# A change to a kernel

A Trainium2 kernel in raw Bass. Each change is traced through the code before it is run; then its result is given, and at the end why.

## The inputs

The reference program's inputs, by name, type and shape:

~~~text
x: float32 [4, 56, 56, 128]
L0_conv_ln1_w: float32 [128]
L0_conv_ln1_b: float32 [128]
L0_conv_w_qkv: float32 [128, 384]
L0_conv_b_qkv: float32 [384]
L0_conv_rpb: float32 [4, 49]
L0_conv_w_proj: float32 [128, 128]
L0_conv_b_proj: float32 [128]
L0_conv_ln2_w: float32 [128]
L0_conv_ln2_b: float32 [128]
L0_conv_w_fc1: float32 [128, 512]
L0_conv_b_fc1: float32 [512]
L0_conv_w_fc2: float32 [512, 128]
L0_conv_b_fc2: float32 [128]
L1_attn_Wq: float32 [128, 128]
L1_attn_bq: float32 [128]
L1_attn_Wk: float32 [128, 128]
L1_attn_bk: float32 [128]
L1_attn_Wv: float32 [128, 128]
L1_attn_bv: float32 [128]
L1_ffn_sigma: float32 [16]
L1_ffn_phi: float32 [4096, 16]
L1_ffn_M_u: float32 [4, 3, 128, 128]
L1_ffn_M_phi_plus: float32 [4, 16, 128, 128]
L1_ffn_M_phi_minus: float32 [4, 16, 128, 128]
L1_ffn_log_weights: float32 [4]
L1_ffn_gumbel: float32 [4]
~~~

## The kernel

This version passes the check below. Parts that the changes do not touch are left out, as marked.

~~~python
import concourse.bass as bass
from concourse import mybir
from concourse.alu_op_type import AluOpType as ALU
from contextlib import ExitStack
import numpy as np
F32 = mybir.dt.float32
BF16 = mybir.dt.bfloat16
I32 = mybir.dt.int32
ACT = mybir.ActivationFunctionType
NB, T, C, NH, HD = 4, 3136, 128, 4, 32
G = 98
TB = 112
# ... lines 13 to 16 left out
SC = HD ** -0.5
BIG = 1.0e30
FC, NCH, SLOTS = 28, 28, 784
# ... lines 20 to 22 left out
NT = 49
LEAD = 11
class Chain:
    def __init__(self, sem):
        self.sem, self.n = sem, 0
    def tick(self, ins):
        self.n += 1
        ins.then_inc(self.sem, 1)
class Carver:
    def __init__(self, buf):
        self.buf, self.at = buf, 0
# ... lines 34 to 49 left out
def order_ab():
    first, rest, fill = {}, {}, {}
    def put(at, firsts="", rests="", fills="", n=0, half=0):
# ... lines 53 to 100 left out
    for i, at in enumerate((7, 8, 10, 11, 12, 14)):
# ... lines 102 to 109 left out
        for half in range(2):
# ... lines 111 to 124 left out
        for half in range(2):
# ... lines 126 to 134 left out
    for at, (w, i) in enumerate(SPECTRUM_ORDER):
# ... lines 136 to 163 left out
    for x, at in ((2, 13), (3, 16), (6, 19), (7, 22), (0, 29)):
# ... lines 165 to 168 left out
    for u in range(max(max(first), max(rest), max(fill)) + 1):
# ... lines 170 to 173 left out
        kept = tile((5, "keep"))
        order += tile((3, "inv")) + [x for x in kept if x not in done] + tile((7, "row")) + first.get(u, [])
        order += tile((4, "turn"), (3, "snorm"), (2, "prob"), (6, "out"), (3, "v_load"), (0, "scores"))
# ... lines 177 to 188 left out
def bank_table(order):
    at = {event: i for i, event in enumerate(order)}
# ... lines 191 to 203 left out
class Front:
    def __init__(self, nc, ctx, D, S, chains):
        self.D, self.S = D, S
# ... lines 207 to 209 left out
        sb = lambda name, shape, dt=F32: ctx.enter_context(nc.sbuf_tensor(name, shape, dt))
# ... lines 211 to 230 left out
        self.half = z.part([4])
# ... lines 232 to 261 left out
    def rows(self, g):
# ... lines 263 to 266 left out
    def bank(self, e, k, n, f=0):
        i, free = self.banks[k, n, f]
        if free:
            e.wait_ge(self.S[free[0]], free[1])
        return self.psum[(0, 1, 5, 7)[i]]
# ... lines 272 to 277 left out
    def tensor(self, e):
        S = self.S
        po = self.psum[6]
        for k, n in self.order:
# ... lines 282 to 298 left out
            elif k == "scores":
# ... lines 300 to 305 left out
                at = 448 * i + 64 * x
# ... lines 307 to 323 left out
            elif k == "out":
# ... lines 325 to 330 left out
                for c in range(2):
                    for h in range(NH):
                        at = 256 * c + 32 * h
# ... lines 334 to 391 left out
            elif k == "p_turn":
# ... lines 393 to 395 left out
                for i, (m, wide) in enumerate(halves):
                    for t in range(wide):
                        at = 256 * i + 128 * t
                        ins = e.transpose(p[:, at:at + 128], m[:, t, :], self.ident[:, :])
                ins.then_inc(S["mturn"], 1)
            elif k == "p_vdft":
                c, half = n // 2, n % 2
# ... lines 403 to 411 left out
        S, D, col = self.S, self.D, self.col
# ... lines 413 to 421 left out
    def scalar(self, e):
        S, col = self.S, self.col
        for k, n in self.order:
# ... lines 425 to 439 left out
            elif k == "q_xt":
# ... lines 441 to 443 left out
                e.activation(self.XTq[n % 2], self.filled("q_turn", n)[:, 0:448], ACT.Identity, bias=col[:, 1:2],
                             scale=col[:, 0:1]).then_inc(S["xtq"], 1)
# ... lines 446 to 487 left out
            elif k == "m_xt":
# ... lines 489 to 493 left out
                e.activation(self.XTm, self.filled("m_turn", n)[:, 0:448], ACT.Identity, bias=col[:, 5:6],
                             scale=col[:, 4:5]).then_inc(S["xtm"], 1)
# ... lines 496 to 555 left out
    def vector(self, v):
        S, ch = self.S, self.dve_steps
        for k, n in self.order:
# ... lines 559 to 584 left out
            elif k == "smax":
# ... lines 586 to 592 left out
                for j in range(2):
                    ins = v.tensor_tensor_reduce(
                        out=self.SB[n % 3][:, j, :], in0=self.psum[2 + j][:, 0:140], in1=self.biasN[:, j, :],
                        scale=1.0, scalar=3.0e38, op0=ALU.add, op1=ALU.min,
# ... lines 597 to 643 left out
            elif k == "a_sum":
# ... lines 645 to 648 left out
                v.tensor_tensor(kv[:, 3, :], kv[:, 3, :], p[:, 0:128], ALU.add).then_inc(S["kvs"], 1)
# ... lines 650 to 652 left out
            elif k == "a_add":
                v.wait_ge(S["addkv"], n + 1)
                v.wait_ge(S["app"], n + 1)
                v.tensor_tensor(self.row(n), self.row(n), self.filled("a_apply", n)[0:TB, :], ALU.add).then_inc(S["t2"], 1)
# ... lines 657 to 666 left out
            elif k == "p_sum" and n < 8:
# ... lines 668 to 670 left out
                v.tensor_tensor(self.dif, self.mp, self.mm, ALU.subtract).then_inc(S["mixed"], 1)
                v.wait_ge(S["mixed"], 10 * n + 9)
                v.tensor_tensor(self.mp, self.mp, self.mm, ALU.add).then_inc(S["mixed"], 1)
            elif k == "p_rest":
# ... lines 675 to 678 left out
                v.tensor_tensor(self.mr[:, 0:wide], src[:, 0:wide], self.mo[i][:, 0:wide], ALU.subtract).then_inc(S["rest"], 1)
            elif k == "p_root":
                sg = self.sg
                for i in range(2):
# ... lines 683 to 685 left out
                    v.wait_ge(ch.sem, ch.n)
                    ch.tick(v.reciprocal(sg[:, 3:4], sg[:, 3:4]))
                    v.wait_ge(ch.sem, ch.n)
                    ch.tick(v.tensor_tensor(sg[:, 3:4], sg[:, 3:4], s, ALU.mult))
                    v.wait_ge(ch.sem, ch.n)
                    ch.tick(v.tensor_tensor(r, r, sg[:, 3:4], ALU.add))
                    v.wait_ge(ch.sem, ch.n)
# ... lines 693 to 695 left out
            elif k == "p_cut":
# ... lines 697 to 700 left out
                else:
                    v.wait_ge(ch.sem, ch.n)
                    ch.tick(v.tensor_tensor(self.vf, self.vf, self.vp[i - 1][:, cs], ALU.subtract))
                    v.wait_ge(ch.sem, ch.n)
# ... lines 705 to 709 left out
    def pick(self, v):
        S, ch, w, lg, tm, mk = self.S, self.dve_steps, self.D["wsel"], self.lg, self.tm, self.mk
# ... lines 712 to 714 left out
        v.wait_ge(ch.sem, ch.n)
        ch.tick(v.reduce_max(tm[:, 16:17], z, mybir.AxisListType.X))
        v.wait_ge(ch.sem, ch.n)
        v.tensor_scalar(z, z, tm[:, 16:17], None, ALU.subtract).then_inc(S["pz"], 1)
        v.wait_ge(S["pexp"], 1)
        ch.tick(v.reciprocal(tm[:, 18:19], tm[:, 17:18]))
        v.wait_ge(ch.sem, ch.n)
        ch.tick(v.tensor_scalar(y, y, tm[:, 18:19], None, ALU.mult))
        v.wait_ge(ch.sem, ch.n)
        ch.tick(v.reduce_max(tm[:, 16:17], y, mybir.AxisListType.X))
        v.wait_ge(ch.sem, ch.n)
        ch.tick(v.tensor_scalar(eq, y, tm[:, 16:17], None, ALU.is_ge))
        ch.tick(v.memset(tm[:, 20:21], 1.0))
        for i in range(4):
            v.wait_ge(ch.sem, ch.n)
            ch.tick(v.tensor_tensor(h[:, i:i + 1], eq[:, i:i + 1], tm[:, 20:21], ALU.mult))
            v.wait_ge(ch.sem, ch.n)
            ch.tick(v.tensor_tensor(tm[:, 20:21], tm[:, 20:21], h[:, i:i + 1], ALU.subtract))
        v.wait_ge(ch.sem, ch.n)
        ch.tick(v.tensor_tensor(w[:, 0:4], h, y, ALU.subtract))
        v.wait_ge(ch.sem, ch.n)
        ch.tick(v.tensor_tensor(w[:, 0:4], w[:, 0:4], y, ALU.add))
        ch.tick(v.tensor_scalar(w[:, 8:16], mk[:, 0, :], h[:, 0:1], None, ALU.mult))
        for i in range(1, 4):
            v.wait_ge(ch.sem, ch.n)
            ch.tick(v.scalar_tensor_tensor(w[:, 8:16], mk[:, i, :], h[:, i:i + 1], w[:, 8:16], ALU.mult, ALU.add))
        v.wait_ge(ch.sem, ch.n)
    def mix(self, v, n):
        S, w = self.S, self.D["wsel"]
        c, half, pair = n // 4, n // 2 % 2, n % 2
# ... lines 745 to 759 left out
    def inverse_root(self, q, k, g):
# ... lines 761 to 765 left out
        q.wait_ge(ch.sem, ch.n)
        ins = q.tensor_tensor(rs, rs, self.half[0:TB, :], ALU.pow)
        if k == 0:
            ch.tick(ins)
            q.wait_ge(ch.sem, ch.n)
            ch.tick(q.tensor_tensor(self.nb[g % 2], mv[:, :, 0], rs, ALU.mult))
            q.wait_ge(ch.sem, ch.n)
            ins = q.tensor_scalar(self.nb[g % 2], self.nb[g % 2], -1.0, None, ALU.mult)
        ins.then_inc(self.S[f"rstd{k}"], 1)
    def gpsimd(self, q):
        S, ch = self.S, self.pool_steps
        for k, n in self.order:
# ... lines 778 to 787 left out
            elif k == "setup" and n == 1:
                q.wait_ge(S["d_first"], 16 * 5)
                q.tensor_scalar(self.col[:, 10:11], self.col[:, 2:3], -SC, None, ALU.mult).then_inc(S["cleared"], 1)
# ... lines 791 to 796 left out
            elif k == "snorm":
                q.wait_ge(S["inv"], n + 1)
                if n >= 3:
                    q.wait_ge(S["turn"], n - 2)
                r = self.mx[n % 4][:, 4:6].rearrange("p (j o) -> p j o", o=1).broadcast_to([128, 2, 140])
                if n == 0:
                    q.wait_ge(ch.sem, ch.n)
                q.tensor_tensor(self.inner(self.PN[n % 3]), self.PB[n % 3], r, ALU.mult).then_inc(S["pn"], 1)
            elif k == "q_pre":
# ... lines 806 to 808 left out
                q.tensor_tensor(self.rows(n), self.rows(n), self.rowb[0:TB, 1:2, :].broadcast_to([TB, 4, 128]),
                                ALU.add).then_inc(S["addp"], 1)
            elif k == "m_mid":
                q.wait_ge(S["xnm"], 2 * n + 2)
                q.tensor_tensor(self.rows(n), self.rows(n), self.rowb[0:TB, 2:3, :].broadcast_to([TB, 4, 128]),
                                ALU.add).then_inc(S["addf"], 1)
# ... lines 815 to 827 left out
            elif k == "a_pre":
                q.wait_ge(S["xnc"], 2 * n + 2)
                q.wait_ge(S["kvw"], 2 * (n // NJ) + 2)
                q.tensor_tensor(self.rows(n), self.rows(n), self.kv[0:TB, 4:5, :].broadcast_to([TB, 4, 128]),
                                ALU.add).then_inc(S["addkv"], 1)
            elif k == "p_load":
                q.memset(self.sg, 1.0).then_inc(S["cleared"], 1)
                for par in range(2):
                    q.dma_start(self.D["VbD"][par, :, KF:KT], self.D["c_ar"][par]).then_inc(S["d_ar"], 16)
# ... lines 837 to 854 left out
        S, D = self.S, self.D
# ... lines 856 to 892 left out
    def sync(self, e):
        S, D = self.S, self.D
        for k, n in self.order:
# ... lines 896 to 920 left out
            elif k == "a_add":
                e.wait_ge(S["t2"], n + 1)
                e.dma_start(self.tokens(D["T2"], n), self.rows(n)).then_inc(
# ... lines 924 to 934 left out
            elif k == "p_load":
                e.dma_start(self.lg[:, 0:4], row_of(D["log_w"])).then_inc(S["d_pick"], 16)
                e.dma_start(self.lg[:, 4:8], row_of(D["gumbel"])).then_inc(S["d_pick"], 16)
                e.dma_start(self.mk, D["c_msk"].rearrange("(o i) j -> o i j", o=1).broadcast_to([128, 4, 8])).then_inc(S["d_pick"], 16)
# ... lines 939 to 941 left out
            elif k == "p_fetch":
                c, half = n // 2, n % 2
# ... lines 944 to 967 left out
            elif k == "p_phi":
                e.wait_ge(S["scores"], 3 * NT)
# ... lines 970 to 1023 left out
class Spectrum:
    def __init__(self, D, S, front):
        self.D, self.S, self.f, self.pool_steps = D, S, front, front.pool_steps
# ... lines 1027 to 1033 left out
        self.PO, self.PE = (x[:, at:at + 1024].rearrange("p (k a x) -> p k a x", k=2, a=2) for at in (3624, 4648))
# ... lines 1035 to 1038 left out
        self.rev = w.part([G], G)
# ... lines 1040 to 1048 left out
    def tensor(self, e, k, n):
        S = self.S
        if k == "f_turn":
            w, a = n // 2, n % 2
            if n == 0:
                e.wait_ge(S["lmax"], NB * NT)
                e.wait_ge(S["keep"], NB * NT)
# ... lines 1056 to 1088 left out
    def scalar(self, e, k, n):
        S = self.S
        if k == "f_dft":
# ... lines 1092 to 1099 left out
            e.activation(dst, src, ACT.Copy).then_inc(S["fu"], 1)
# ... lines 1101 to 1112 left out
    def vector(self, v, k, n):
        S = self.S
        if k == "f_turn":
# ... lines 1116 to 1123 left out
            if a == 0:
                v.tensor_tensor(ev[:, 0:2, :], ua[:, 0:2, :], pv, ALU.add)
                v.tensor_tensor(od[:, 0:2, :], ua[:, 0:2, :], pv, ALU.subtract).then_inc(S["evod"], 1)
                return
            v.tensor_tensor(ev[:, 2:4, :], ur[:, 0:2, :], pv, ALU.add)
            v.tensor_tensor(od[:, 2:4, :], pv, ur[:, 0:2, :], ALU.subtract).then_inc(S["evod"], 1)
        elif k == "f_fold":
# ... lines 1131 to 1134 left out
            v.tensor_tensor(self.fold[:, 0, 0], ev[:, 0:2, :], ev[:, 2:4, :], ALU.add)
            v.tensor_tensor(self.fold[:, 0, 1], ev[:, 0:2, :], ev[:, 2:4, :], ALU.subtract)
            v.tensor_tensor(self.fold[:, 1, 0], od[:, 0:2, :], od[:, 2:4, :], ALU.subtract)
            v.tensor_tensor(self.fold[:, 1, 1], od[:, 0:2, :], od[:, 2:4, :], ALU.add).then_inc(S["folded"], 1)
        elif k == "f_rotate":
            v.wait_ge(S["folded"], n + 1)
            for t, z, s1, op in ((self.PO, self.OD[n % 2], 1, ALU.add), (self.PE, self.EV[n % 2], 2, ALU.subtract)):
                v.wait_ge(S["part"], 2 * n + (2 if t is self.PE else 1))
                for x, s in ((1, s1), (0, 0)):
                    for a in range(2):
                        ins = v.scalar_tensor_tensor(z[:, 2 * x + a, :], z[:, a, :], self.spin[:, s, a:a + 1], t[:, x, a, :],
                                                     ALU.mult, op if s == 0 else ALU.subtract)
                ins.then_inc(S["rotated"], 1)
    def sync(self, e, k, n):
        S, D = self.S, self.D
        if k == "f_rev":
# ... lines 1151 to 1157 stand in the diff
            b, mp = n // 2, n % 2
            rows = lambda x: D["Un"][b, 392 * x:392 * x + 392, 256 * mp:256 * mp + 256].rearrange("(a p) x -> p a x", p=G)
            if n == 0:
                e.wait_ge(S["d_un0"], 16 * 11)
                e.wait_ge(S["d_un1"], 16 * 10)
            if n == 6:
                e.wait_ge(S["d_un0"], 16 * (13 if k == "f_early" else 14))
                e.wait_ge(S["d_un1"], 16 * (12 if k == "f_early" else 14))
            if n >= 2:
                e.wait_ge(S["evod"], 2 * (n - 2) + 2)
            if n < 6 or k == "f_early":
                e.dma_start(self.UA[n % 2], rows(0)).then_inc(S[f"d_u{n % 2}"], 16)
            if k == "f_load":
                e.dma_start(self.UR[n % 2], rows(1)).then_inc(S[f"d_u{n % 2}"], 16)
# ... lines 1172 to 1176 left out
SPECTRUM_SIGNALS = "d_once d_u0 d_u1 d_ud0 d_ud1 revmm evod folded part rotated dft fu".split()
# ... lines 1178 to 1180 left out
def load_rows(e, D, S, c):
    if c in (0, 14):
        e.wait_ge(S["d_ud0" if c == 0 else "d_ud1"], 16 * NB)
    if c >= 2:
        e.wait_ge(S["u7"], 2 if c == 2 else c + 1)
    e.dma_start(D["UL1" if c == 1 else "UL"].rearrange("d b s x -> d b (s x)"), D["Ud"][:, :, FC * 8 * c:FC * 8 * c + FC * 8]
                ).then_inc(S["d_once" if c == 1 else "d_ul"], 16)
# ... lines 1188 to 1190 left out
class Filters:
    STAGES = 2 * NCH
    def __init__(self, nc, ctx, D, S, chains):
        self.D, self.S, self.pool_steps = D, S, chains["pool"]
        sb = lambda name, shape, dt=F32: ctx.enter_context(nc.sbuf_tensor(name, shape, dt))
        self.banks = D["banks"]
        self.M = D["zone"][:, :].bitcast(BF16)[0:KT].rearrange("p (a e d) -> p a e d", a=2, e=128)
        self.Gm = sb("Gm", [128, 2, 224, 64])
# ... lines 1199 to 1203 left out
    def order():
        out = [("load", 0, 0), ("load", 1, 0), ("load", 2, 0)] + [("filter", 0, i) for i in range(32)]
        last = Filters.STAGES - 1
        for s in range(last + 1):
            P = s // 4
# ... lines 1209 to 1222 left out
    def slot(self, t):
        at = 512 * (t % (8 if t < 32 else 4))
        return self.banks[:, at:at + 512].rearrange("p (e x) -> p e x", x=256)[:, :, 0:224]
    def tensor(self, e):
        S = self.S
        for k, s, i in self.order():
            P, half, par = s // 4, s // 2 % 2, s % 2
            if k == "filter":
# ... lines 1231 to 1237 left out
                for u in ((t, t + 1) if whole and t % 2 == 0 else () if whole else (t,)):
                    if u >= 8:
                        e.wait_ge(S["gm_dve" if u % 2 else "gm_act"], (u - (4 if u >= 36 else 8)) // 2 + 1)
# ... lines 1241 to 1251 left out
                ins.then_inc(S["gmm"], 1)
            elif k == "sums":
# ... lines 1254 to 1256 left out
                if i == 0:
                    e.wait_ge(S["gm_act"], 16 * (s + 1))
                    e.wait_ge(S["gm_dve"], 16 * (s + 1))
                if s % 4 == 0 and i in (0, 14):
                    e.wait_ge(S["u7"], 2 * P + ch + 2 if s or i else 1)
                if s == 0 and i == 6:
                    e.wait_ge(S["u7"], 2)
                if par == 0 and i % 8 == 0 and s >= 2:
                    e.wait_ge(S["ys"], 4 * (s // 2 - 1) + bk + 1)
# ... lines 1266 to 1271 left out
                ins.then_inc(S["sums"], 1)
    def evict_filter(self, e, s, i):
        t = 32 * s + i
        e.wait_ge(self.S["gmm"], t + 1)
        if s == 1 and i < 2:
            e.wait_ge(self.S["d_ud1"], 64)
        if s >= 2 and i < 2:
            e.wait_ge(self.S["sums"], 28 * (s - 1))
        return self.Gm[:, s % 2, :, 2 * i:2 * i + 2], self.slot(t).rearrange("d e x -> d x e")
    def scalar(self, e):
        S = self.S
        for k, s, i in self.order():
            if k == "filter" and i % 2 == 0:
                dst, src = self.evict_filter(e, s, i)
                e.activation(dst, src, ACT.Copy).then_inc(S["gm_act"], 1)
            elif k == "sums" and s % 2 and i in (7, 15, 23, 27):
                bk, n = i // 8, 2 if i == 27 else 4
                e.wait_ge(S["sums"], 28 * s + i + 1)
                if s >= 2:
                    e.wait_ge(S["d_y"], 64 * (s // 2))
                e.activation(self.YS[:, 4 * bk:4 * bk + n, :].rearrange("p g x -> p (g x)"),
                             self.banks[:, 2048 + 512 * bk:2048 + 512 * bk + 128 * n], ACT.Copy).then_inc(S["ys"], 1)
    def vector(self, v):
        S = self.S
        for k, s, i in self.order():
            if k == "filter" and i % 2:
                dst, src = self.evict_filter(v, s, i)
                v.tensor_copy(dst, src).then_inc(S["gm_dve"], 1)
    def gpsimd(self, q):
        S, D = self.S, self.D
        for k, c, _ in self.order():
            if k != "load":
                continue
            u, u7, w = D["UL1" if c == 1 else "UL"], self.U7[c % 3], D["TW"][c % 2]
            q.wait_ge(S["d_once" if c == 1 else "d_ul"], 32 if c == 1 else 16 * max(c, 1))
            if c >= 3:
                q.wait_ge(S["sums"], 28 * (4 * ((c - 3) // 2) + 3) + 14 * ((c - 3) % 2 + 1))
            q.wait_ge(S[f"d_tw{c % 2}"], 16 * (c // 2 + 1))
            if c:
                q.wait_ge(S["u7"], c + 1)
            for s0, s1 in ((0, 12), (12, FC)) if c == 0 else ((0, FC),):
                self.planes(q, c, u[:, :, s0:s1], u7[:, s0:s1], w[:, :, s0:s1], s1 - s0)
    def planes(self, q, c, u, u7, w, n):
        S, ch = self.S, self.pool_steps
# ... lines 1316 to 1322 left out
        else:
# ... lines 1324 to 1326 left out
            q.wait_ge(ch.sem, ch.n)
            if c == NCH // 2:
                q.tensor_copy(same[:, 0], got[:, 0])
                ch.tick(q.tensor_scalar(same[:, 1], got[:, 1], -1.0, None, ALU.mult))
                q.wait_ge(ch.sem, ch.n)
        R, I, re, im = src[:, :, 1:4, 0], src[:, :, 1:4, 1], a[:, :, :, 0], a[:, :, :, 1]
        q.tensor_tensor(im, I, cc[1], ALU.mult)
        ch.tick(q.tensor_tensor(re, R, cc[0], ALU.mult))
        q.wait_ge(ch.sem, ch.n)
        q.tensor_tensor(spare, R, cc[1], ALU.mult)
        ch.tick(q.tensor_tensor(re, re, im, ALU.add))
        q.wait_ge(ch.sem, ch.n)
        ch.tick(q.tensor_tensor(im, I, cc[2], ALU.mult))
        q.wait_ge(ch.sem, ch.n)
        q.tensor_tensor(im, im, spare, ALU.subtract).then_inc(S["u7"], 1)
    def sync(self, e):
        S, D = self.S, self.D
        for k, c, _ in self.order():
            if k == "v_load":
                if c >= 2:
                    e.wait_ge(S["gmm"], 128 * (c - 1))
                load_spectra(e, D, S, c)
            elif k == "load":
                if c >= 2:
                    e.wait_ge(S["u7"], c)
                    load_twiddles(e, D, S, c)
                if c:
                    load_rows(e, D, S, c)
            elif k == "store":
                e.wait_ge(S["ys"], 4 * c + 4)
                P, half = c // 2, c % 2
                for x in range(4):
                    e.dma_start(D["Yd"][56 * P:56 * P + 56].rearrange("(g s) r h x -> s r g h x", s=4)[x, :, :, half, :],
                                self.YS[32 * x:32 * x + 32, :, :]).then_inc(S["d_y"], 16)
            elif k == "inverse":
                e.wait_ge(S["gmm"], 32 * (Filters.STAGES - 3 + c))
                if c < 2:
# ... lines 1364 to 1400 stand in the diff
        sb = lambda name, shape, dt=F32: ctx.enter_context(nc.sbuf_tensor(name, shape, dt))
        self.psum = D["psum"]
        yl1 = sb("YL1", [G, 8192])
# ... lines 1404 to 1417 stand in the diff
        self.EVT = [t.rearrange("p (a x) -> p a x", a=4) for t in (early, late[:, 0:784])]
        self.ODT = late[:, 784:1960].rearrange("p (i a x) -> p i a x", i=3, a=2)
        self.cos, self.sin, self.neg = (late[:, at:at + 2] for at in (1960, 1962, 1964))
        self.out = D["out"].rearrange("b h w c -> b (h w c)").rearrange("b (j x) -> b j x", x=512)
    def bank(self, kind, t):
        return self.psum[INVERSE_USES.index((kind, t)) % 8][0:G, :]
    def wait_bank(self, e, kind, t):
        i = INVERSE_USES.index((kind, t)) - 8
        if i >= 0:
            k, u = INVERSE_USES[i]
            name, n = {"two": ("half", u + 1), "four": ("gh", 2 * u + 2), "crossed": ("rows", 2 * u + 1),
                       "straight": ("rows", 2 * u + 2), "turn": ("turned", 2 * u + 2)}[k]
            e.wait_ge(self.S[name], n)
    def even(self, e, kind, t):
        n, q = t // 2, t % 2
        p, x, lo = self.bank(kind, t), G * q, 2 if kind == "two" else 0
# ... lines 1434 to 1437 left out
        ins.then_inc(self.S["idft"], 1)
    def odd(self, e, kind, t, blocks):
        n, q = t // 2, t % 2
        p, x, cut = self.bank(kind, t), G * q, t < 2
        for c in range(2):
            table, k, s = {("straight", 0): (2, 1, 1), ("straight", 1): (1, 0, 0),
                           ("crossed", 0): (0, 1, 0), ("crossed", 1): (2, 0, 1)}[kind, c]
            for a in blocks:
                ins = e.matmul(p[:, 256 * c:256 * c + 256], self.ODT[:, table, a, x:x + G], self.BF[n % 2][:, k, s, a],
                               start=a == 0 and (c == 0 or not cut), stop=a == 1 and (c == 1 or not cut))
# ... lines 1448 to 1456 stand in the diff
        e.wait_ge(S["yc"], 1)
        for t in range(2):
            self.even(e, "two", t)
            self.even(e, "four", t)
        e.wait_ge(S["fixed"], 2)
        e.wait_ge(S["ys"], 4 * NCH)
# ... lines 1463 to 1482 stand in the diff
            self.wait_bank(e, "straight", t)
# ... lines 1484 to 1520 stand in the diff
        if t >= 2:
            e.wait_ge(self.S["gh"], 2 * (t - 2) + 2)
        e.activation(self.PB[t % 2][:, :], self.bank("two", t), ACT.Copy).then_inc(self.S["half"], 1)
    def fix(self, e, n):
        e.wait_ge(self.S["bf"], 4 * n + 2)
        for s in range(2):
            e.activation(self.BF[n % 2][0:1, :, s, 0, :], self.YC[n % 2][0:1, :, 4 + s].rearrange("p k q x -> p k (q x)"),
                         ACT.Copy).then_inc(self.S["fixed"], 1)
    def combine(self, v, n, h, k, a0=0, a1=4):
        S = self.S
        yl = self.YL[n % 2][h].rearrange("p (n r h k e) -> p n r h k e", n=8, r=2, h=2, k=2)[:, 2 * a0:2 * a1]
        yc = self.YC[n % 2].rearrange("p k a q (h e) -> p k (a q) h e", h=2)
        hs, op = slice(8 * h + 2 * a0, 8 * h + 2 * a1), (ALU.subtract, ALU.add)[k]
        ins = v.tensor_tensor(yc[:, k, hs], yl[:, :, 0, :, k], yl[:, :, 1, :, 1 - k], op)
        if h == 0:
            self.steps.tick(ins)
            v.wait_ge(self.steps.sem, self.steps.n)
            ins = v.tensor_copy(yc[0:1, k, 0:2], yl[0:1, 0:2, k, :, k])
# ... lines 1539 to 1554 stand in the diff
        self.combine(v, n, 1, 1).then_inc(S["yc"], 1)
    def butterfly(self, v, n, a):
        yc, bf = self.YC[n % 2].rearrange("p k a q x -> p k a (q x)"), self.BF[n % 2]
        plus, minus = yc[:, :, 4 + 2 * a], yc[:, :, 5 + 2 * a]
        if n < 2:
            v.wait_ge(self.S["gmm"], 32 * (Filters.STAGES - 2))
        elif a == 0:
# ... lines 1562 to 1580 stand in the diff
        v.wait_ge(S["idft"], INVERSE_DONE["four", t])
        v.tensor_tensor(gh[:, 0, :], pa, pb[:, :], ALU.add).then_inc(S["gh"], 1)
# ... lines 1583 to 1590 stand in the diff
        ch.tick(v.scalar_tensor_tensor(self.EO[:, 0], crossed, self.sin[:, q:q + 1], gh[:, 0, :], ALU.mult, ALU.add))
        v.wait_ge(ch.sem, ch.n - 1)
        v.scalar_tensor_tensor(sc[:, 1], crossed, self.cos[:, q:q + 1], self.EO[:, 1], ALU.mult, ALU.add).then_inc(S["rows"], 1)
        v.wait_ge(ch.sem, ch.n)
# ... lines 1595 to 1613 stand in the diff
            self.whole(v, t - 1)
            if 2 <= t < 16:
                self.outer(v, t)
            if t < 14:
                n = t // 2 + 1 + t % 2
                if t % 2 and n < 8:
                    self.combine_late(v, n)
                    v.wait_ge(S["yc"], 2 * n + 1)
                    self.butterfly(v, n, 0)
                elif t % 2 == 0:
                    self.combine_early(v, n)
                    self.butterfly(v, n, 1)
    def gpsimd(self, q):
        S = self.S
        q.wait_ge(S["d_t2a"], 64)
        q.wait_ge(S["d_t2b"], 48)
        q.wait_ge(S["d_t2"], 16 * 14)
        q.wait_ge(S["d_t2c"], 112)
        for n in range(7):
            q.wait_ge(S["kept"], 4 * n + 4)
            q.wait_ge(S["turned"], 4 * n + 4)
            self.add_rows(q, n, slice(0, 4))
        for name, count, rows in (("turned", 30, slice(0, 4, 3)), ("kept", 32, slice(1, 2)), ("turned", 32, slice(2, 3))):
# ... lines 1637 to 1654 stand in the diff
    with ExitStack() as ctx:
        names = FRONT_SIGNALS + SPECTRUM_SIGNALS + FILTER_SIGNALS + INVERSE_SIGNALS
        S = {n: ctx.enter_context(nc.semaphore(n)) for n in names}
        chains = {n: Chain(ctx.enter_context(nc.semaphore(f"chain_{n}"))) for n in ("dve", "pool")}
        dr = lambda name, shape, dt=F32: nc.dram_tensor(name, shape, dt, kind="Internal").ap()
        banks = ctx.enter_context(nc.psum_tensor("banks", [128, 8 * 512], F32))
        zone = ctx.enter_context(nc.sbuf_tensor("zone", [128, 16384], F32))
        D = dict(x=x, ln1_w=ln1_w, ln1_b=ln1_b, w_qkv=w_qkv, b_qkv=b_qkv, rpb=rpb, w_proj=w_proj, b_proj=b_proj,
                 ln2_w=ln2_w, ln2_b=ln2_b, w_fc1=w_fc1, b_fc1=b_fc1, w_fc2=w_fc2, b_fc2=b_fc2,
                 Wq=Wq, bq=bq, Wk=Wk, bk=bk, Wv=Wv, bv=bv, sigma=sigma, phi=phi, M_u=M_u, M_pp=M_pp, M_pm=M_pm,
                 log_w=log_w, gumbel=gumbel, c_id=c_id, c_fwd=c_fwd, c_vdft=c_vdft, c_tw=c_tw, c_inv=c_inv,
                 c_ar=c_ar, c_msk=c_msk, c_rev=c_rev, out=out, zone=zone,
# ... lines 1667 to 1669 left out
                 VbD=dr("VbD", [2, 2, KT, NCH, 56], BF16), psum=[banks[:, 512 * i:512 * i + 512] for i in range(8)],
                 wsel=ctx.enter_context(nc.sbuf_tensor("wsel", [128, 24], F32)),
                 IV=[zone[0:G, 0:784], zone[0:G, 8192:10158]],
                 BF=[zone[0:G, at:at + 2048].rearrange("p (k s a x) -> p k s a x", k=2, s=2, a=2) for at in (1024, 10240)],
                 YL0=[zone[0:G, 4096:8192], zone[0:G, 12288:16384]], banks=banks)
        D["V"] = [ctx.enter_context(nc.sbuf_tensor(f"V{i}", [KT, 2, 224], BF16)) for i in range(2)]
        D["TW"] = [ctx.enter_context(nc.sbuf_tensor(f"TW{i}", [128, 3, FC], F32)) for i in range(2)]
        D["UL"] = ctx.enter_context(nc.sbuf_tensor("UL", [128, NB, FC, 8], F32))
# ... lines 1678 to 1702 left out
def tables():
    NP_, J = 1568, 784
    even = np.concatenate([np.arange(0, 784, 4), np.arange(2, 784, 4)])
    odd = np.stack([4 * np.arange(196) + 1, 1 - 4 * np.arange(196)], 1).reshape(392)
    odd[1] = -783
# ... lines 1708 to 1728 left out
    tc, ts = np.cos(th(1.0, slots)), np.sin(th(1.0, slots))
    tci = tc.copy()
    tci[0] = -1.0
    tw = np.stack([tc, ts, tci]).reshape(3, NCH, FC).transpose(1, 0, 2)
    w = np.full(784, 2.0)
# ... lines 1734 to 1739 left out
    pair = 4.0 * np.arange(196)[:, None]
    last = pair.copy()
    last[0, 0] = 784.0
    C1, C2 = wc * np.cos(th(jr, ev)), -wc * np.sin(th(jr, evi))
    OC, OS = 2.0 / NP_ * np.cos(th(jr, pair)), 2.0 / NP_ * np.sin(th(jr, last))
    rows = lambda a: a.reshape(-1, 98, 196).transpose(1, 0, 2).reshape(98, -1)
    inv = np.concatenate([rows(C1), rows(C2), rows(-OC), rows(OC), rows(OS), spin[:, 0], spin[:, 1], spin[:, 2]], 1)
    f = lambda a: np.ascontiguousarray(a, dtype=np.float32)
    return f(fwd), f(vdft), f(tw), f(inv)
def shape_constants():
    fwd, vdft, tw, inv = tables()
    ar = np.zeros((2, 6, NCH, 2, FC, 2), np.float32)
    ar[:, 0:3, :, 0, :, 0] = 1
# ... lines 1753 to 1761 stand in the diff
    import concourse.bacc as _bacc
    from concourse import mybir as _mybir
    from concourse.bass_utils import run_bass_kernel_spmd as _run
    nc = _bacc.Bacc("TRN2", target_bir_lowering=False, num_devices=1)
    arrays, args = {}, []
    consts = shape_constants()
    for name, a in [(n, inputs[n]) for n in _INS] + list(consts.items()):
        a = _np.ascontiguousarray(a)
        arrays[f"in_{name}_dram"] = a
        args.append(nc.dram_tensor(f"in_{name}_dram", a.shape, _mybir.dt.from_np(a.dtype), kind="ExternalInput").ap())
    args.append(nc.dram_tensor("out_0_dram", (4, 56, 56, 128), _mybir.dt.float32, kind="ExternalOutput").ap())
# ... lines 1773 to 1775 left out
~~~

## The check

Each version is built for the chip and then run in the instruction-level simulator with its race detector on. The run must end, and the outputs must be finite and agree with the reference within bounds. A version can fail by a data race, a semaphore race, a deadlock, NaN or inf, wrong values, a read of memory that it has not written, or a refusal by the build. The simulator fills memory that was never written with NaN and refuses most reads of bytes that still belong to an earlier tile.

## Change 1, to the kernel above

~~~diff
--- before.py
+++ after.py
@@ -1151,7 +1151,7 @@
             e.wait_ge(S["d_t2"], 16 * 14)
             e.wait_ge(S["xnu"], 42)
             e.wait_ge(S["pv"], NB * NT)
-            e.dma_start(self.rev[:, :], D["c_rev"]).then_inc(S["d_u0"], 16)
+            e.dma_start(self.rev[:, :], D["c_rev"][:, 0, :]).then_inc(S["d_u0"], 16)
         elif k == "f_tables":
             e.dma_start(self.F, D["c_fwd"]).then_inc(S["d_once"], 16)
         elif k in ("f_load", "f_early"):
@@ -1364,37 +1364,39 @@
                     e.dma_start(D["IV"][c], D["c_inv"][:, (0, 784)[c]:(784, 2750)[c]]).then_inc(S["d_iv"], 16)
                 elif c == 2:
                     e.wait_ge(S["d_y"], 64 * (NCH // 2))
-                    for a in range(4):
-                        load_y(e, D, D["YL0"], a, 0, 0).then_inc(S["d_ylh"], 16)
+                    load_half(e, D, S, 0, 0)
                 else:
                     e.wait_ge(S["d_y"], 64 * (NCH - 2))
                     for a in range(4, 8):
-                        load_y(e, D, D["YL0"], a, 0, 0, 0, (G, G, 70, 70)[a - 4]).then_inc(S["d_yl0"], 16)
+                        load_y(e, D, D["YL0"], a, 0, 0, 0, (G, G, 70, 70)[a - 4]).then_inc(S["d_late0"], 16)
                     e.wait_ge(S["sums"], 28 * (Filters.STAGES - 1))
                     e.dma_start(D["rev"], D["c_rev"]).then_inc(S["d_rev"], 16)
-                    for a in range(8):
-                        load_y(e, D, D["YL1"], a, 0, 1, 0, G if a < 6 else 70).then_inc(S["d_yl1"], 16)
-        e.wait_ge(S["d_ylh"], 64)
+                    load_half(e, D, S, 1, 0)
+        e.wait_ge(S["d_late0"], 64)
         e.wait_ge(S["d_y"], 64 * NCH)
         for a in range(6, 8):
-            load_y(e, D, D["YL0"], a, 0, 0, 70, G).then_inc(S["d_ylh"], 16)
-        for a in range(6, 8):
-            load_y(e, D, D["YL1"], a, 0, 1, 70, G).then_inc(S["d_yl1"], 16)
-FILTER_SIGNALS = "gmm gm_act gm_dve u7 sums ys d_m0 d_m1 d_m2 d_m3 d_v0 d_v1 d_tw0 d_tw1 d_ul d_y d_ylh d_yl0 d_yl1 d_iv d_rev".split()
+            load_y(e, D, D["YL0"], a, 0, 0, 70, G).then_inc(S["d_late0"], 16)
+        load_half(e, D, S, 1, 1)
+FILTER_SIGNALS = "gmm gm_act gm_dve u7 sums ys d_m0 d_m1 d_m2 d_m3 d_v0 d_v1 d_tw0 d_tw1 d_ul d_y d_early0 d_early1 d_late0 d_late1 d_iv d_rev".split()
 def load_y(e, D, yl, a, b, pp, p0=0, p1=G):
     first, step = (G * a, 1) if a < 4 else (392 + 196 * (a // 2 - 2) + a % 2, 2)
     rows = D["Yd"][first + step * p0:first + step * (p1 - 1) + 1:step]
     src = rows.rearrange("s (p r b) h x -> s b p r (h x)", r=2, b=4)[:, b, 2 * pp:2 * pp + 2]
     return e.dma_start(yl[a // 4][p0:p1, 1024 * (a % 4):1024 * (a % 4) + 1024].rearrange("s (p r x) -> s p r x", p=2, r=2), src)
+def load_half(e, D, S, n, h):
+    for a in range(4 * h, 4 * h + 4):
+        load_y(e, D, D[f"YL{n % 2}"], a, n // 2, n % 2).then_inc(S[f"d_{('early', 'late')[h]}{n % 2}"], 16)
 def out_rows(A, n, k):
     b, pp = n // 2, n % 2
     return A[b, 392 * k:392 * k + 392, 256 * pp:256 * pp + 256].rearrange("(a p) x -> p a x", p=G)
 INVERSE_USES = [("two", 0), ("four", 0), ("two", 1), ("four", 1), ("straight", 0), ("crossed", 0), ("straight", 1), ("crossed", 1),
-                ("turn", 0)]
-for _t in range(2, 16):
-    INVERSE_USES += [("two", _t), ("four", _t), ("straight", _t), ("crossed", _t), ("turn", _t - 1)]
-INVERSE_USES.append(("turn", 15))
-INVERSE_DONE = {use: i + 1 for i, use in enumerate([use for use in INVERSE_USES if use[0] != "turn"])}
+                ("two", 2), ("four", 2), ("straight", 2), ("crossed", 2), ("turn", 0)]
+for _t in range(3, 16):
+    INVERSE_USES += [("two", _t), ("four", _t), ("straight", _t), ("crossed", _t), ("turn", _t - 2)]
+INVERSE_USES += [("turn", 14), ("turn", 15)]
+INVERSE_ORDER = ("two0 four0 two1 four1 two2 four2 straight0 crossed0 straight1 crossed1 straight2 crossed2 " + " ".join(
+    f"two{t} four{t} straight{t} crossed{t}" for t in range(3, 16))).split()
+INVERSE_DONE = {use: INVERSE_ORDER.index(use[0] + str(use[1])) + 1 for use in INVERSE_USES if use[0] != "turn"}
 class Inverse:
     def __init__(self, nc, ctx, D, S, chains):
         self.D, self.S, self.steps = D, S, chains["dve"]
@@ -1404,14 +1406,13 @@
         D["YL1"] = [yl1[:, 0:4096], yl1[:, 4096:8192]]
         self.YL = [D["YL0"], D["YL1"]]
         self.YC = [sb("YC0", [G, 2, 8, 2, 128])]
-        D["rev"] = sb("rev2", [G, G])[:, :]
+        D["rev"] = sb("rev2", [G, 2, G])[:, :, :]
         self.YC.append(sb("YC1", [G, 2, 8, 2, 128]))
-        self.RN = [sb(f"RN{i}", [G, 2, 4, 256]) for i in range(2)]
+        self.RN = [sb(f"RN{i}", [G, 2, 4, 256]) for i in range(3)]
         self.PB = [sb(f"PB{i}", [G, 512]) for i in range(2)]
         self.GH = [sb(f"GH{i}", [G, 2, 512]) for i in range(2)]
         self.EO = sb("EO", [G, 2, 512])
-        self.SC = sb("SC", [G, 2, 2, 256])
-        self.DF = [sb(f"DF{i}", [G, 2, 256]) for i in range(2)]
+        self.SC = [sb(f"SC{i}", [G, 2, 2, 256]) for i in range(3)]
         self.NT = [sb(f"NT{i}", [G, 2, 256]) for i in range(2)]
         self.BF = D["BF"]
         early, late = D["IV"]
@@ -1448,9 +1449,10 @@
         return ins
     def turn(self, e, t):
         self.wait_bank(e, "turn", t)
-        e.wait_ge(self.S["tdif"], t + 1)
-        e.matmul(self.bank("turn", t), self.D["rev"], self.DF[t % 2].rearrange("p a x -> p (a x)"), start=True, stop=True
-                 ).then_inc(self.S["tmm"], 1)
+        e.wait_ge(self.S["rows"], 2 * t + 2)
+        for c in range(2):
+            ins = e.matmul(self.bank("turn", t), self.D["rev"][:, c, :], self.SC[t % 3][:, :, c, :], start=c == 0, stop=c == 1)
+        ins.then_inc(self.S["tmm"], 1)
     def tensor(self, e):
         S = self.S
         e.wait_ge(S["d_iv"], 32)
@@ -1463,20 +1465,19 @@
         for t in range(2):
             self.odd(e, "straight", t, (0,))
             self.odd(e, "crossed", t, (0,))
-        e.wait_ge(S["bf"], 4)
-        for t in range(2):
-            self.odd(e, "straight", t, (1,)).then_inc(S["idft"], 1)
-            self.odd(e, "crossed", t, (1,)).then_inc(S["idft"], 1)
-        e.wait_ge(S["d_rev"], 16)
-        self.turn(e, 0)
         for t in range(2, 16):
             n = t // 2
             if t % 2 == 0:
-                e.wait_ge(S["yc"], 2 * n + 2)
+                e.wait_ge(S["yc"], 2 * n + 2 if n > 1 else 2)
             self.wait_bank(e, "two", t)
             self.even(e, "two", t)
             self.wait_bank(e, "four", t)
             self.even(e, "four", t)
+            if t == 2:
+                e.wait_ge(S["bf"], 4)
+                for u in range(2):
+                    self.odd(e, "straight", u, (1,)).then_inc(S["idft"], 1)
+                    self.odd(e, "crossed", u, (1,)).then_inc(S["idft"], 1)
             if t % 2 == 0:
                 e.wait_ge(S["fixed"], 2 * n + 2)
                 e.wait_ge(S["bf"], 4 * n + 4)
@@ -1484,37 +1485,41 @@
             self.odd(e, "straight", t, (0, 1)).then_inc(S["idft"], 1)
             self.wait_bank(e, "crossed", t)
             self.odd(e, "crossed", t, (0, 1)).then_inc(S["idft"], 1)
-            self.turn(e, t - 1)
+            if t == 2:
+                e.wait_ge(S["d_rev"], 16)
+            self.turn(e, t - 2)
+        self.turn(e, 14)
         self.turn(e, 15)
     def scalar(self, e):
         S = self.S
-        self.keep_half(e, 0)
-        self.keep_half(e, 1)
         self.fix(e, 0)
-        for t in range(1, 18):
-            if 2 <= t < 16:
+        for t in range(3):
+            self.keep_half(e, t)
+        self.fix(e, 1)
+        for t in range(1, 19):
+            if 3 <= t < 16:
                 self.keep_half(e, t)
-            if t >= 2:
-                self.turned(e, t - 2)
+            if t >= 3:
+                self.turned(e, t - 3)
             if t <= 16:
                 self.kept(e, t - 1)
-            if t % 2 == 1 and t < 15:
+            if t % 2 == 1 and 3 <= t < 15:
                 self.fix(e, t // 2 + 1)
     def kept(self, e, t):
         S, w, n, q = self.S, self.D["wsel"], t // 2, t % 2
         e.wait_ge(S["tsum"], t + 1)
-        if q == 0 and n >= 2:
-            e.wait_ge(S[f"d_o{n % 2}"], 32 * (n // 2))
+        if q == 0 and n >= 3:
+            e.wait_ge(S[f"d_o{n % 3}"], 32 * (n // 3))
         for k in range(2):
             at = 8 + 4 * k + q
-            e.activation(self.RN[n % 2][:, k, q], self.NT[t % 2][:, k, :], ACT.Copy, scale=w[0:G, at:at + 1]).then_inc(S["kept"], 1)
+            e.activation(self.RN[n % 3][:, k, q], self.NT[t % 2][:, k, :], ACT.Copy, scale=w[0:G, at:at + 1]).then_inc(S["kept"], 1)
     def turned(self, e, t):
         S, w, n, q = self.S, self.D["wsel"], t // 2, t % 2
         p = self.bank("turn", t)
         e.wait_ge(S["tmm"], t + 1)
         for x, k in ((0, 1), (1, 0)):
             at = 8 + 4 * k + 3 - q
-            e.activation(self.RN[n % 2][:, k, 3 - q], p[:, 256 * x:256 * x + 256], ACT.Copy, scale=w[0:G, at:at + 1]
+            e.activation(self.RN[n % 3][:, k, 3 - q], p[:, 256 * x:256 * x + 256], ACT.Copy, scale=w[0:G, at:at + 1]
                          ).then_inc(S["turned"], 1)
     def keep_half(self, e, t):
         e.wait_ge(self.S["idft"], INVERSE_DONE["two", t])
@@ -1539,16 +1544,18 @@
         return ins
     def combine_early(self, v, n):
         S = self.S
+        v.wait_ge(S[f"d_early{n % 2}"], 64 * (n // 2 + 1))
         if n == 0:
-            v.wait_ge(S["d_ylh"], 64)
             v.wait_ge(S["sums"], 28 * (Filters.STAGES - 1))
+        elif n == 1:
+            v.wait_ge(S["sums"], 28 * Filters.STAGES)
         elif n >= 2:
             v.wait_ge(S["idft"], INVERSE_DONE["four", 2 * n - 3])
         self.combine(v, n, 0, 0)
         self.combine(v, n, 0, 1).then_inc(S["yc"], 1)
     def combine_late(self, v, n):
         S = self.S
-        v.wait_ge(S[f"d_yl{n % 2}"], (64 if n % 2 == 0 else 160) + 128 * (n // 2))
+        v.wait_ge(S[f"d_late{n % 2}"], (64 if n % 2 else 96) + 64 * (n // 2))
         if n >= 2:
             v.wait_ge(S["fixed"], 2 * (n - 2) + 2)
         self.combine(v, n, 1, 0)
@@ -1562,19 +1569,18 @@
             v.wait_ge(self.S["idft"], INVERSE_DONE["crossed", 2 * n - 3])
         v.tensor_tensor(bf[:, :, 0, a, :], plus, minus, ALU.add).then_inc(self.S["bf"], 1)
         v.tensor_tensor(bf[:, :, 1, a, :], minus, plus, ALU.subtract).then_inc(self.S["bf"], 1)
-    def first_blocks(self, v):
+    def first_blocks(self, v, a):
         S = self.S
-        v.wait_ge(S["d_yl0"], 64)
-        self.steps.tick(self.combine(v, 0, 1, 0, 0, 2))
-        self.steps.tick(self.combine(v, 0, 1, 1, 0, 2))
+        v.wait_ge(S["d_late0"], (64, 96)[a])
+        self.steps.tick(self.combine(v, 0, 1, 0, 2 * a, 2 * a + 2))
+        ins = self.combine(v, 0, 1, 1, 2 * a, 2 * a + 2)
+        if a == 0:
+            self.steps.tick(ins)
+        else:
+            ins.then_inc(S["yc"], 1)
+            v.wait_ge(S["yc"], 3)
         v.wait_ge(self.steps.sem, self.steps.n)
-        self.butterfly(v, 0, 0)
-        v.wait_ge(S["d_ylh"], 96)
-        self.steps.tick(self.combine(v, 0, 1, 0, 2, 4))
-        self.combine(v, 0, 1, 1, 2, 4).then_inc(S["yc"], 1)
-        v.wait_ge(self.steps.sem, self.steps.n)
-        v.wait_ge(S["yc"], 2)
-        self.butterfly(v, 0, 1)
+        self.butterfly(v, 0, a)
     def outer(self, v, t):
         S, pb, pa, gh = self.S, self.PB[t % 2], self.bank("four", t), self.GH[t % 2]
         v.wait_ge(S["half"], t + 1)
@@ -1583,8 +1589,10 @@
         v.tensor_tensor(gh[:, 1, :], pa, pb[:, :], ALU.subtract).then_inc(S["gh"], 1)
     def whole(self, v, t):
         S, ch, q, gh = self.S, self.steps, t % 2, self.GH[t % 2]
-        sc, straight, crossed = self.SC.rearrange("p a c x -> p a (c x)"), self.bank("straight", t), self.bank("crossed", t)
+        sc, straight, crossed = self.SC[t % 3].rearrange("p a c x -> p a (c x)"), self.bank("straight", t), self.bank("crossed", t)
         v.wait_ge(S["gh"], 2 * t + 2)
+        if t >= 3:
+            v.wait_ge(S["tmm"], t - 2)
         v.wait_ge(S["idft"], INVERSE_DONE["straight", t])
         ch.tick(v.scalar_tensor_tensor(self.EO[:, 1], straight, self.neg[:, q:q + 1], gh[:, 1, :], ALU.mult, ALU.add))
         v.wait_ge(S["idft"], INVERSE_DONE["crossed", t])
@@ -1595,19 +1603,18 @@
         v.scalar_tensor_tensor(sc[:, 0], straight, self.cos[:, q:q + 1], self.EO[:, 0], ALU.mult, ALU.add).then_inc(S["rows"], 1)
         v.wait_ge(S["rows"], 2 * t + 2)
         if t >= 2:
-            v.wait_ge(S["tmm"], t - 1)
             v.wait_ge(S["kept"], 2 * t - 2)
-        v.tensor_tensor(self.DF[t % 2][:, :, :], self.SC[:, :, 0, :], self.SC[:, :, 1, :], ALU.subtract).then_inc(S["tdif"], 1)
-        v.tensor_tensor(self.NT[t % 2][:, :, :], self.SC[:, :, 0, :], self.SC[:, :, 1, :], ALU.add).then_inc(S["tsum"], 1)
+        v.tensor_tensor(self.NT[t % 2][:, :, :], self.SC[t % 3][:, :, 0, :], self.SC[t % 3][:, :, 1, :], ALU.add).then_inc(S["tsum"], 1)
     def vector(self, v):
         S = self.S
         self.combine_early(v, 0)
-        self.first_blocks(v)
+        self.first_blocks(v, 0)
+        self.combine_early(v, 1)
         self.outer(v, 0)
+        self.outer(v, 1)
+        self.first_blocks(v, 1)
         self.combine_late(v, 1)
-        self.outer(v, 1)
-        self.combine_early(v, 1)
-        v.wait_ge(S["yc"], 3)
+        v.wait_ge(S["yc"], 4)
         for a in range(2):
             self.butterfly(v, 1, a)
         for t in range(1, 17):
@@ -1637,18 +1644,22 @@
             q.wait_ge(S["kept"], 30)
             q.wait_ge(S[name], count)
             self.add_rows(q, 7, rows)
-        q.wait_ge(S["d_o0"], 32 * 4)
-        q.wait_ge(S["d_o1"], 32 * 3 + 96)
+        q.wait_ge(S["d_o0"], 32 * 3)
+        q.wait_ge(S["d_o1"], 32 * 2 + 96)
+        q.wait_ge(S["d_o2"], 32 * 2)
     def add_rows(self, q, n, rows):
         for k in range(2):
-            q.dma_start(out_rows(self.out, n, k)[:, rows], self.RN[n % 2][:, k, rows], accum_op=ALU.add).then_inc(self.S[f"d_o{n % 2}"], 16)
+            q.dma_start(out_rows(self.out, n, k)[:, rows], self.RN[n % 3][:, k, rows], accum_op=ALU.add).then_inc(self.S[f"d_o{n % 3}"], 16)
     def sync(self, e):
         S, D = self.S, self.D
-        for n in range(6):
-            e.wait_ge(S["yc"], 2 * n + 2)
-            for a in (4, 5, 6, 7, 0, 1, 2, 3):
-                load_y(e, D, self.YL[n % 2], a, (n + 2) // 2, n % 2).then_inc(S[f"d_yl{n % 2}"], 16)
-INVERSE_SIGNALS = "yc idft half gh bf fixed rows tdif tsum tmm turned kept d_o0 d_o1".split()
+        for n, h, combined in ((2, 0, 1), (2, 1, 3), (3, 0, 2), (3, 1, 4)):
+            e.wait_ge(S["yc"], combined)
+            load_half(e, D, S, n, h)
+        for n in range(4, 8):
+            for h in (1, 0):
+                e.wait_ge(S["yc"], 2 * (n - 2) + 2 - h)
+                load_half(e, D, S, n, h)
+INVERSE_SIGNALS = "yc idft half gh bf fixed rows tsum tmm turned kept d_o0 d_o1 d_o2".split()
 def program(nc, x, ln1_w, ln1_b, w_qkv, b_qkv, rpb, w_proj, b_proj, ln2_w, ln2_b, w_fc1, b_fc1, w_fc2, b_fc2,
             Wq, bq, Wk, bk, Wv, bv, sigma, phi, M_u, M_pp, M_pm, log_w, gumbel,
             c_id, c_fwd, c_vdft, c_tw, c_inv, c_ar, c_msk, c_rev, out):
@@ -1753,9 +1764,10 @@
     ar[:, 0:3, 0, 0, 0, 1] = 1
     ar[0, 3:6, :, 1, :, 0] = 1
     ar[0, 3:6, 0, 1, 0, 1] = 1
+    rev = np.eye(G, dtype=np.float32)[::-1]
     msk = np.array([[1.0 if J < 8 >> i else 0.0 for J in range(8)] for i in range(4)], np.float32)
     return {"c_id": np.eye(128, dtype=np.float32), "c_fwd": fwd, "c_vdft": vdft, "c_tw": tw, "c_inv": inv,
-            "c_ar": ar.reshape(2, 6, NCH, 2, 56).transpose(0, 3, 1, 2, 4), "c_msk": msk, "c_rev": np.eye(G, dtype=np.float32)[::-1]}
+            "c_ar": ar.reshape(2, 6, NCH, 2, 56).transpose(0, 3, 1, 2, 4), "c_msk": msk, "c_rev": np.stack([rev, -rev], 1)}
 _INS = ['x', 'L0_conv_ln1_w', 'L0_conv_ln1_b', 'L0_conv_w_qkv', 'L0_conv_b_qkv', 'L0_conv_rpb', 'L0_conv_w_proj', 'L0_conv_b_proj', 'L0_conv_ln2_w', 'L0_conv_ln2_b', 'L0_conv_w_fc1', 'L0_conv_b_fc1', 'L0_conv_w_fc2', 'L0_conv_b_fc2', 'L1_attn_Wq', 'L1_attn_bq', 'L1_attn_Wk', 'L1_attn_bk', 'L1_attn_Wv', 'L1_attn_bv', 'L1_ffn_sigma', 'L1_ffn_phi', 'L1_ffn_M_u', 'L1_ffn_M_phi_plus', 'L1_ffn_M_phi_minus', 'L1_ffn_log_weights', 'L1_ffn_gumbel']
 def kernel(**inputs):
     import numpy as _np
~~~

### Trace

**Step 1. Hunks in order.**
- `f_rev`: loads `c_rev[:, 0, :]` into the spectrum's `rev`.
- Filters `sync`: `d_ylh/d_yl0/d_yl1` become `d_early0/1` and `d_late0/1`; `load_half` is new.
- `INVERSE_USES` and `INVERSE_DONE`: turns run two trips late; stage 2 evens precede the second blocks of stages 0 and 1.
- Buffers: `rev2` [G,2,G], three `RN`, three `SC`, no `DF`.
- `turn`: two accumulating matmuls from `SC`, no `tdif`.
- Tensor, scalar and vector: reordered; `first_blocks` is split in two.
- `whole`: waits `tmm` before its `SC` writes.
- gpsimd: `d_o0..2`. Inverse `sync`: half loads. `c_rev` is stacked to [98,2,98].

**Step 2. Is `c_rev` used consistently?** The host gives `np.stack([rev, -rev], 1)`, shape [98,2,98]. The spectrum takes plane 0, [98,98]; the inverse takes all of it into `rev2` [98,2,98]. Both match.

**Step 3. Half loads and counts.** Sync issues four late loads (`d_late0` 64), waits 64, then issues two more (96). So 64 can only mean the first four. `first_blocks(0)` waits 64 and reads blocks 4, 5; `first_blocks(1)` waits 96. For n=2, `combine_late` wants 96+64=160; n=4 wants 224; n=6 wants 288. Each later load adds 64. For `d_late1`: n=1 wants 64, n=3 128, n=7 256. `d_early` wants 64·(n//2+1). All agree.

Are rows stored before they are read? Partial a=6,7 stop at p=69, row 727; 26 stores cover 56·13=728 rows. `load_half(1, 0)` reads rows below 392. `load_half(1, 1)` follows `d_y` 64·NCH.

**Step 4. `yc` order.** DVE increments: early 0 → 1, early 1 → 2, `first_blocks(1)` → 3, `combine_late(1)` → 4, then late 2 → 5, early 2 → 6, late n → 2n+1, early n → 2n+2. Inverse `sync` waits (2,0)→1, (2,1)→3, (3,0)→2, (3,1)→4, then 2(n-2)+1 for late and 2(n-2)+2 for early. Each is the combine that last read that half. Tensor waits 1, then 2 for n=1, then 2n+2: early n each time.

**Step 5. Space and overlay.** Does the larger inverse set land on live filter bytes? `Gm` is 114688 B, 57344 per half, and the waits on `sums` suggest that the inverse buffers lie over it; the exact contexts are left out. If they start together, the ends are about: YL1 32768, YC0 49152, rev2 49936, YC1 66320, RN 90896, PB 94992, GH 103184, EO 107280, SC 119568, NT 123664. YC1 crosses into the second half of `Gm`, and `combine_early(1)` now waits `sums` 28·STAGES. GH is written after that on DVE.

PB is written after `idft`, whose matmuls follow every `sums` matmul; the Trainium skill, on TensorE, says that matmuls complete in program order. SC1, SC2 and NT pass the end of `Gm`, perhaps over YS or U7. `whole(0)` comes after `d_late0` 96, which follows all `d_y`; U7's last readers are the `sums` matmuls. No live byte is hit on the printed lines. The growth is about 12 KiB over the old inverse set; the full total cannot be formed.

**Step 6. Tensor start by hand.** Evens 0 and 1 use banks 0-3 (`idft` 1-4). Then `fixed` 2: scalar's `fix(0)` now comes first and waits `bf` 2, from `butterfly(0,0)` in `first_blocks(0)`. That needs `d_late0` 64 and, before it, `d_early0`, `sums` and `gmm` counts of the filter part, none of which waits for the inverse, so no cycle. First blocks go to banks 4-7.

At t=2: `yc` 2; two2 is use 8, bank 0, waits `half` 1; four2, bank 1, waits `gh` 2 from `outer(0)`. Then `bf` 4: `first_blocks(1)` follows `outer(1)`, which needs `half` 2 and `idft` 4. All are reachable. Second blocks raise `idft` to 7-10, as `INVERSE_ORDER` says. Straight2 (bank 2) waits `half` 2, `fixed` 4, `bf` 8; `fix(1)` comes after `keep_half(2)`, which needs `idft` 5 and `gh` 2. Crossed2 (bank 3) waits `gh` 4. Turn 0 (bank 4) waits `rows` 2.

Do the split groups survive? With `cut`, only c=0 a=0 has `start`; c=1 finds clear bits and overwrites; a=1 adds. Evens of stage 2 lie in other banks.

**Step 7. Middle and last trips.** t=3: two3 is use 13, after crossed0, `rows` 1; four3 after straight1, `rows` 4; straight3, `rows` 3; crossed3, `half` 3; turn 1, `gh` 6. Vector trip 2 gives `whole(1)` then `outer(2)`, so both arrive. t=4: two4 `rows` 6; straight4 waits `turned` 2, from scalar trip 3, and `fixed` 6, from the end of that trip after `tsum` 3. Vector trip 3 starts with `whole(2)`, needing `kept` 2, from `kept(0)`. No loop closes.

General: `outer(t)` needs `keep_half(t)` at scalar trip t, which follows `kept(t-2)`, whose `whole(t-2)` ran at vector trip t-1. Last: turn 14 (use 78) waits `rows` 30, turn 15 `rows` 32 from `whole(15)` in vector trip 16, needing `tmm` 13 from turn 12. Scalar ends with `turned(15)` at 18.

**Step 8. New rotation hazards.** `SC[t%3]` was last read by turn t-3; `whole` waits `tmm` t-2 before writing. NT's other reader `kept(t-2)` gives `kept` 2t-2, waited. `turn` waits `rows` 2t+2, covering both halves of `SC`.

RN: `kept(2n)` waits `d_o{n%3}` ≥ 32·(n//3): n=3→32, n=7→64. `turned(2n)` follows on the same queue. Ends: o0 96, o1 64+96, o2 64, equal to the final waits.

BF and YC: `combine_late(n)` waits `fixed` 2(n-2)+2; `combine_early(3)` waits four3; `butterfly(3,0)` waits crossed3. All name the last readers on other engines.

**Step 9. Values and operands of `turn`.** The removed difference was plane 0 minus plane 1, then reversed; now rev·SC0 + (-rev)·SC1 in one bank with start on c=0 and stop on c=1. Same value up to rounding in fp32. The moving operand is [98,2,256] with outer step 512 elements, 512 columns in all, against a 2-D [98,512] output. Partition comes from dim 0, and 512 fp32 is one bank. Does the builder accept unequal ranks with equal sizes? The Trainium skill does not say, and no printed line refuses it. It remains open and small.

**Step 10. Weighing.** No fault followed from any step. The riskiest new access is turn's late read of `SC[t % 3]`, closed by `v.wait_ge(S["tmm"], t - 2)`; next is YC1 over the last `Gm` half, closed by the wait for `28 * Filters.STAGES`. What remains is the rank of the matmul operand and unseen space. The forecast is a pass.

Verdict before the run: it passes the check (chance of passing: 85 in 100).

### Result

The version passed the check. It also gave the right result on a Trainium2 chip.

## Why change 1 passed

A near version failed with a data race:

~~~text
RaceCondition: Single-core race (core 0)
WRITE(YC1) without proper synchronization with prior op READ(Gm) which is PE instruction #20737, but this WRITE is only synchronized with PE instructions through #20735.
Prior Instruction I-34385 :  PE Matmult out=[dt.float32@banks_set+133120:[[4096, 32], [1, 128]]] in=[dt.float32@Gm_set+14464:[[28672, 128], [1, 128]], dt.float32@U72_set+72:[[1568, 128], [1, 32]]] start_tensor_calc=False stop_tensor_calc=False tile_size=(128, 32) tile_position=(0, 32) 
[cut]
~~~

From that version to this one:

~~~diff
--- before.py
+++ after.py
@@ -1548,4 +1548,6 @@
         if n == 0:
             v.wait_ge(S["sums"], 28 * (Filters.STAGES - 1))
+        elif n == 1:
+            v.wait_ge(S["sums"], 28 * Filters.STAGES)
         elif n >= 2:
             v.wait_ge(S["idft"], INVERSE_DONE["four", 2 * n - 3])
~~~

The easiest place to break is the first write of YC1. In the kernel before the change `combine_late(1)` came first. Its wait for `d_yl1` at 160 counted two loads issued after `d_y` reached `64 * NCH`, so all `sums` were done.

Now `self.combine_early(v, 1)` runs earlier, and in the near version it waits only for `d_early1`. Those four loads come from `load_half(e, D, S, 1, 0)`, issued after `sums` reached `28 * (Filters.STAGES - 1)`. That count covers stages 0 to 54. Stage 55 is odd and reads plane 1 of `Gm`.

The near version lacks `elif n == 1:` with `v.wait_ge(S["sums"], 28 * Filters.STAGES)`. Its message names WRITE(YC1) against READ(Gm) by PE instruction #20737, ordered only through #20735. The printed offset `Gm_set+14464` lies past one plane of 224·64 = 14336 elements, at row 2 of plane 1. That is likely an early sum of stage 55, just beyond the count the loads had waited for.

The added wait holds DVE until all `28 * Filters.STAGES` increments have arrived. Rule, from the message: a write over bytes that another engine still reads needs a wait covering that read. The near version on a chip: not run.

The trace in hindsight. The forecast was right. Step 5 decided it: YC1 was placed at about bytes 49936 to 66320, across the plane boundary at 57344, and closed by the `28 * Filters.STAGES` wait. The message confirms that YC1 overlays `Gm`; byte 4·14464 = 57856 lies within that range.



Step 5 assumed that the two contexts start together, which rests on left-out lines. Step 10 ranked the `SC` read ahead of YC1; both have closing lines. The pass settles step 9's doubt about the matmul's operand ranks, and step 5's unformed space total. The chip run separately shows a right result there.

To carry over. When a reorder gives an overlaid buffer an earlier first write, check that its wait covers the old buffer's last reader; of other engines' work, a load's semaphore proves only what its issuer had waited for.
